# Re-timing of the per-slot side jobs on the tensor, scalar, vector and Pool engines, with some matmul jobs split into pieces

A Trainium2 kernel in raw Bass, reviewed for correctness before it was run.

## The reference

~~~python
import numpy as np
import jax
import jax.numpy as jnp
def _softmax(x, axis=-1):
    return jax.nn.softmax(x, axis=axis)
def _gelu(x):
    return jax.nn.gelu(x, approximate=True)
def _silu(x):
    return jax.nn.silu(x)
def _sigmoid(x):
    return jax.nn.sigmoid(x)
def _layernorm(x, axis=-1, eps=1e-05):
    m = jnp.mean(x, axis=axis, keepdims=True)
    v = jnp.var(x, axis=axis, keepdims=True)
    return (x - m) / jnp.sqrt(v + eps)
def _scatter_add(tgt, idx, src, axis=0):
    return tgt.at[idx].add(src)
def _segment_sum(src, seg, n):
    return jax.ops.segment_sum(src, seg, n)
kernel_name = 'mk_adj_resnorm_d1_adj_r2_607cfe'
def setup_inputs(seed: int=0):
    np.random.seed(seed)
    _w = jnp.asarray
    def _rec_inputs():
        import jax
        import jax.numpy as jnp
        _gk = jax.random.key(seed)
        x = -0.0002928 + 1 * jax.random.normal(jax.random.fold_in(_gk, 1), (16, 512, 256), jnp.float32)
        _a = jax.random.bernoulli(jax.random.fold_in(_gk, 2), 0.0078125, (16, 512, 512))
        _a = jnp.logical_or(_a, jnp.eye(512, dtype=bool))
        adj = _a.astype(jnp.int32)
        return (x, adj)
    x, adj = _rec_inputs()
    def _L0_gnn_setup():
        import jax, jax.numpy as jnp
        import numpy as np
        B, N, D = (8, 512, 256)
        NH = 8
        DK = D // NH
        key = jax.random.key(seed)
        ks = jax.random.split(key, 6)
        x = jax.random.normal(ks[0], (B, N, D), dtype=jnp.float32)
        adj = jax.random.randint(ks[1], (B, N, N), 0, 2, dtype=jnp.int32)
        adj = jnp.maximum(adj, jnp.eye(N, dtype=jnp.int32)[None])
        s = 1.0 / np.sqrt(D)
        Wq = jax.random.normal(ks[2], (D, D), dtype=jnp.float32) * s
        Wk = jax.random.normal(ks[3], (D, D), dtype=jnp.float32) * s
        Wv = jax.random.normal(ks[4], (D, D), dtype=jnp.float32) * s
        Wo = jax.random.normal(ks[5], (D, D), dtype=jnp.float32) * s
        return {'x': x, 'adj': adj, 'Wq': Wq, 'Wk': Wk, 'Wv': Wv, 'Wo': Wo}
    _L0_gnn_all = _L0_gnn_setup()
    _L0_gnn_in = {k: v for k, v in _L0_gnn_all.items() if k in ('Wq', 'Wk', 'Wv', 'Wo')}
    del _L0_gnn_all
    return {'x': x, 'adj': adj, 'L0_gnn_Wq': _L0_gnn_in['Wq'], 'L0_gnn_Wk': _L0_gnn_in['Wk'], 'L0_gnn_Wv': _L0_gnn_in['Wv'], 'L0_gnn_Wo': _L0_gnn_in['Wo']}
def reference(x, adj, L0_gnn_Wq, L0_gnn_Wk, L0_gnn_Wv, L0_gnn_Wo):
    import jax
    import jax.numpy as jnp
    def _L0_gnn_ref(x, adj, Wq, Wk, Wv, Wo):
        import jax, jax.numpy as jnp
        import numpy as np
        B, N, D = (8, 512, 256)
        NH = 8
        DK = D // NH
        b, n, d = x.shape
        sqrt_dk = jnp.asarray(np.sqrt(DK), dtype=x.dtype)
        def heads(t):
            return t.reshape(b, n, NH, DK).transpose(0, 2, 1, 3)
        q = heads(x @ Wq)
        k = heads(x @ Wk)
        v = heads(x @ Wv)
        scores = jnp.einsum('bhnd,bhmd->bhnm', q, k) / sqrt_dk
        mask = adj.astype(bool)[:, None]
        scores = jnp.where(mask, scores, -jnp.inf)
        attn = jax.nn.softmax(scores, axis=-1)
        out = jnp.einsum('bhnm,bhmd->bhnd', attn, v)
        out = out.transpose(0, 2, 1, 3).reshape(b, n, d)
        return jax.nn.relu(out) @ Wo
    x = _layernorm(x + _L0_gnn_ref(x, adj, L0_gnn_Wq, L0_gnn_Wk, L0_gnn_Wv, L0_gnn_Wo), axis=-1)
    return x
_drawn_inputs = setup_inputs
def setup_inputs(seed=0):
    import zlib
    import numpy as np
    out = dict(_drawn_inputs(seed))
    spreads = {}
    factors = {}
    for name, (base, spread) in spreads.items():
        noise = np.random.default_rng([zlib.crc32(name.encode()), seed]).standard_normal(out[name].shape)
        drawn = base * np.exp(spread * noise) if base else spread * noise
        out[name] = jnp.asarray(drawn.astype(out[name].dtype))
    for name, factor in factors.items():
        out[name] = (out[name] * factor).astype(out[name].dtype)
    return out
~~~

## The kernel before

This version passed the check below.

~~~python
from contextlib import ExitStack
import concourse.bass as bass
from concourse import mybir
F32 = mybir.dt.float32
F32R = mybir.dt.float32r
BF16 = mybir.dt.bfloat16
I32 = mybir.dt.int32
ALU = mybir.AluOpType
ACT = mybir.ActivationFunctionType
B, N, D, H = 16, 512, 256, 8
DK = D // H
P = 128
NT = N // P
KT = D // P
HG = P // DK
G = H // HG
TILES = H * NT
ROWS = 3 * DK
SCALE = 1.0 / float(DK) ** 0.5
MASKED = -1.0e30
EPS = 1e-5
PACKS = 6 * 16
SEEDED = (0, 1, 2, 3)
AHEAD = 2
ST_BANKS = 3
FIRST, LAST = -3, B
LOOP_FROM, LOOP_TO = 2, B - 4
class Batch:
    def __init__(self, off, j=None, low=0):
        self.off, self.j, self.low = off, j, low
    def plus(self, n):
        return Batch(self.off + n, self.j, self.low)
    @property
    def parity(self):
        return self.off % 2
    @property
    def exists(self):
        return self.j is not None or 0 <= self.off < B
    def count(self, per_batch, k):
        if self.j is None:
            return self.off * per_batch + k
        assert 2 * self.low * per_batch + self.off * per_batch + k > 0
        return self.j * (2 * per_batch) + (self.off * per_batch + k)
    def count_of_parity(self, per_batch, k):
        if self.j is None:
            return (self.off // 2) * per_batch + k
        assert (self.low + self.off // 2) * per_batch + k > 0
        return self.j * per_batch + ((self.off // 2) * per_batch + k)
    @property
    def index(self):
        return self.off if self.j is None else self.j * 2 + self.off
def wait(eng, sem, value):
    if not isinstance(value, int) or value > 0:
        eng.wait_ge(sem, value)
def wait_apart(eng, sem, value, passed):
    if not isinstance(value, int) or value > 0:
        eng.wait_ge(sem, value).then_inc(passed, 1)
def run_periods(eng, period):
    for b in range(FIRST, LOOP_FROM):
        period(Batch(b))
    with eng.Fori(LOOP_FROM // 2, LOOP_TO // 2) as j:
        for off in range(2):
            period(Batch(off, j, LOOP_FROM // 2))
    for b in range(LOOP_TO, LAST + 1):
        period(Batch(b))
SHORT = [
    (0, 1, "x_t", 0, 2), (0, 3, "x_t", 1, 2),
    (1, 1, "max_t", 1, 0), (1, 2, "den", 1, -1), (1, 3, "qk", 0, 2),
    (2, 3, "qk", 1, 2),
    (3, 1, "qk", 2, 2), (3, 3, "qk", 3, 2),
    (4, 1, "out", 0, -1), (4, 3, "out", 1, -1),
    (5, 1, "max_t", 0, 1), (5, 2, "den", 0, 0), (5, 3, "mask_t", 0, 1),
    (6, 1, "mask_t", 1, 1),
    (7, 1, "v", 0, 1), (7, 3, "v", 1, 1),
]
def graph_attention(nc, x, adj, wq, wk, wv, wo, out):
    with ExitStack() as ctx:
        def sb(name, shape, dt):
            return ctx.enter_context(nc.sbuf_tensor(name, shape, dt))
        def psum(name):
            return ctx.enter_context(nc.psum_tensor(name, [P, 512], F32))
        def sem(name):
            return ctx.enter_context(nc.semaphore(name))
        w_sb = {n: sb(f"w_{n}", [P, KT, D], F32) for n in "qkvo"}
        ident = sb("ident", [P, P], F32)
        ident_bf = sb("ident_bf", [P, P], BF16)
        ones = sb("ones", [P, DK], F32)
        minus_half = sb("minus_half", [P, NT], F32)
        x_in = sb("x_in", [P, NT, D], F32)
        adj_in = sb("adj_in", [P, NT // 2, N], I32)
        y = sb("y", [P, NT, D], F32)
        mask = [sb(f"mask{p}", [P, NT, N], BF16) for p in range(2)]
        mask_t = [sb(f"mask_t{p}", [P, NT, N], BF16) for p in range(2)]
        x_t = [sb(f"x_t{p}", [P, KT, N], F32) for p in range(2)]
        hi = [[sb(f"hi_{n}{g}", [P, N], F32R) for g in range(G)] for n in "qk"]
        lo = [[sb(f"lo_{n}{g}", [P, N], F32R) for g in range(G)] for n in "qk"]
        q_pack = [sb(f"q_pack{p}", [P, H, N], F32R) for p in range(2)]
        k_pack = [sb(f"k_pack{p}", [P, H, N], F32R) for p in range(2)]
        v_sb = [sb(f"v_sb{p}", [P, NT, D], F32) for p in range(2)]
        row_max = [sb(f"row_max{p}", [P, NT, H], F32) for p in range(2)]
        neg_max = sb("neg_max", [HG, N], F32R)
        probs_t = sb("probs_t", [P, H - 1, NT, N], F32)
        probs_sum = sb("probs_sum", [P, HG, N], F32)
        inv_den = sb("inv_den", [P, N], F32)
        attn_t = [sb(f"attn_t{g}", [P, N], F32) for g in range(G)]
        stats = sb("stats", [P, NT, 6], F32)
        mean_var = sb("mean_var", [P, NT, 2], F32)
        var_eps = sb("var_eps", [P, NT], F32)
        rstd = sb("rstd", [P, NT], F32)
        ps_s = [psum(f"ps_s{i}") for i in range(2)]
        ps_st = [psum(f"ps_st{i}") for i in range(ST_BANKS)]
        ps_pv = psum("ps_pv")
        ps_short = [psum(f"ps_short{i}") for i in range(2)]
        w_loaded = sem("w_loaded")
        x_loaded = sem("x_loaded")
        adj_loaded = sem("adj_loaded")
        residual_loaded = sem("residual_loaded")
        packs_laid = [[sem(f"packs_laid{p}{g}") for g in range(G)] for p in range(2)]
        max_laid = [[sem(f"max_laid{p}{g}") for g in range(G)] for p in range(2)]
        out_stored = sem("out_stored")
        bits_set = sem("bits_set")
        x_t_ready = sem("x_t_ready")
        qk_ready = sem("qk_ready")
        max_t_ready = sem("max_t_ready")
        mask_t_ready = sem("mask_t_ready")
        v_ready = sem("v_ready")
        out_ready = sem("out_ready")
        scores_ready = sem("scores_ready")
        scores_t_ready = sem("scores_t_ready")
        den_ready = sem("den_ready")
        pv_ready = sem("pv_ready")
        mask_seeded = sem("mask_seeded")
        x_t_copied = sem("x_t_copied")
        hi_copied = sem("hi_copied")
        max_copied = sem("max_copied")
        mask_t_copied = sem("mask_t_copied")
        v_copied = sem("v_copied")
        probs_ready = sem("probs_ready")
        consts_made = sem("consts_made")
        mask_made = sem("mask_made")
        lo_copied = sem("lo_copied")
        max_done = sem("max_done")
        inv_den_made = sem("inv_den_made")
        attn_ready = sem("attn_ready")
        residual_added = sem("residual_added")
        stats_made = sem("stats_made")
        mean_var_made = sem("mean_var_made")
        var_eps_made = sem("var_eps_made")
        normed = sem("normed")
        dve_passed = sem("dve_passed")
        sp_passed = sem("sp_passed")
        zeroed = sem("zeroed")
        idents_made = sem("idents_made")
        partly_summed = sem("partly_summed")
        probs_summed = sem("probs_summed")
        rstd_made = sem("rstd_made")
        def buffer_of(h):
            return h if h < H - 1 else HG - 1
        def bank_before(n):
            return n - ST_BANKS if n >= ST_BANKS else (TILES - 1 - (TILES - 1 - n) % ST_BANKS) - TILES
        x_v = x.rearrange("b (t p) d -> b p t d", p=P)
        adj_v = adj.rearrange("b (t p) m -> b p t m", p=P)
        out_v = out.rearrange("b (t p) d -> b p t d", p=P)
        SHORT_READ = {"x_t": (x_t_copied, 2), "qk": (lo_copied, 4), "max_t": (max_copied, 2),
                      "mask_t": (mask_t_copied, 2), "v": (v_copied, 2), "out": (residual_added, 2),
                      "den": (inv_den_made, 2 * NT)}
        def wait_short_bank(eng, b, i):
            while True:
                i -= 2
                if i < 0:
                    b, i = b.plus(-1), i + len(SHORT)
                if b.j is None and b.off < FIRST:
                    return
                _, _, job, part, rel = SHORT[i]
                if b.plus(rel).exists:
                    s, per = SHORT_READ[job]
                    each = NT if job == "den" else 1
                    wait(eng, s, b.plus(rel).count(per, each * (part + 1)))
                    return
        block = ctx.enter_context(nc.Block())
        @block.sync
        def _(sp):
            for n, w in zip("qkvo", (wq, wk, wv, wo)):
                sp.dma_start(w_sb[n][:, :, :], w.rearrange("(k p) n -> p k n", p=P)).then_inc(w_loaded, 16)
            def lay_out(b, prev, g):
                wait_apart(sp, lo_copied, b.count(4, 2 * g + 2), sp_passed)
                if prev.exists:
                    wait(sp, scores_t_ready, prev.count(TILES, NT * HG * (g + 1)))
                for pack, srcs in ((q_pack, (hi[0], lo[0], hi[0])), (k_pack, (hi[1], hi[1], lo[1]))):
                    for c, src in enumerate(srcs):
                        sp.dma_start(pack[b.parity][c * DK:(c + 1) * DK, g * HG:(g + 1) * HG, :].bitcast(F32),
                                     src[g][:, :].bitcast(F32)).then_inc(packs_laid[b.parity][g], 16)
            def load_adj(b, half):
                wait_apart(sp, mask_made, b.count(2, half), sp_passed)
                sp.dma_start(adj_in[:, :, :], adj_v[b.index, :, 2 * half:2 * half + 2, :]).then_inc(adj_loaded, 16)
            def period(b):
                nx, pk, last = b.plus(3), b.plus(2), b.plus(-1)
                if nx.exists:
                    wait_apart(sp, x_t_ready, nx.count(2, 0), sp_passed)
                    sp.dma_start(x_in[:, :, :], x_v[nx.index]).then_inc(x_loaded, 16)
                if last.exists:
                    wait_apart(sp, out_stored, last.count(16, 0), sp_passed)
                    sp.dma_start(y[:, :, :], x_v[last.index]).then_inc(residual_loaded, 16)
                if pk.exists:
                    load_adj(pk, 1)
                    lay_out(pk, b, 0)
                if nx.exists:
                    load_adj(nx, 0)
                if last.exists:
                    wait_apart(sp, normed, last.count(1, 1), sp_passed)
                    sp.dma_start(out_v[last.index], y[:, :, :]).then_inc(out_stored, 16)
                if pk.exists:
                    lay_out(pk, b, 1)
            run_periods(sp, period)
            sp.wait_ge(out_stored, 16 * B)
        @block.tensor
        def _(pe):
            pe.wait_ge(idents_made, 2)
            pe.wait_ge(consts_made, 1)
            pe.wait_ge(w_loaded, 64)
            for bank in ps_st:
                for t in range(NT):
                    mm = pe.matmul(bank[:, t * P:(t + 1) * P], ident_bf[:, :], ident_bf[:, :], start=(t == 0),
                                   stop=(t == NT - 1), skip_group_check=True)
            mm.then_inc(bits_set, 1)
            def scores(b, h, t):
                if h % HG == 0 and t == 0:
                    wait(pe, packs_laid[b.parity][h // HG], b.count_of_parity(PACKS, PACKS))
                wait(pe, max_done, b.count(TILES, NT * h + t - 1))
                pe.matmul(ps_s[t % 2][:, :], q_pack[b.parity][0:ROWS, h, t * P:(t + 1) * P],
                          k_pack[b.parity][0:ROWS, h, :], start=True, stop=True).then_inc(scores_ready, 1)
            def scores_transposed(b, h, t):
                if h % HG == 0 and t == 0:
                    wait(pe, max_laid[b.parity][h // HG], b.count_of_parity(16, 16))
                bank, seeded = ps_st[(NT * h + t) % ST_BANKS], t in SEEDED
                if seeded:
                    pe.wait_ge(mask_seeded, b.count(len(SEEDED) * H, len(SEEDED) * h + SEEDED.index(t) + 1))
                else:
                    if h == 0:
                        pe.wait_ge(mask_t_copied, b.count(2, 2))
                    wait(pe, probs_ready, b.count(TILES, bank_before(NT * h + t) + 1))
                mm = pe.matmul(bank[:, :], k_pack[b.parity][0:ROWS + 1, h, t * P:(t + 1) * P],
                               q_pack[b.parity][0:ROWS + 1, h, :], start=not seeded, stop=seeded, skip_group_check=True)
                if not seeded:
                    mm = pe.matmul(bank[:, :], ident_bf[:, :], mask_t[b.parity][:, t, :], start=False, stop=True,
                                   skip_group_check=True)
                mm.then_inc(scores_t_ready, 1)
            def probs_times_v(b, g, t):
                if t == 0:
                    wait(pe, probs_ready, b.count(TILES, NT * HG * (g + 1)))
                    wait(pe, v_copied, b.count(2, 2))
                    wait(pe, attn_ready, b.count(2, g))
                for i in range(HG):
                    h = g * HG + i
                    mm = pe.matmul(ps_pv[i * DK:(i + 1) * DK, :], v_sb[b.parity][:, t, h * DK:(h + 1) * DK],
                                   probs_t[:, buffer_of(h), t, :], start=(t == 0), stop=(t == NT - 1))
                if t == NT - 1:
                    mm.then_inc(pv_ready, 1)
            def denominators(b, g, bank):
                wait(pe, probs_summed, b.count(H, HG * (g + 1)))
                for i in range(HG):
                    mm = pe.matmul(bank[i * DK:(i + 1) * DK, :], ones[:, :], probs_sum[:, i, :],
                                   start=True, stop=True)
                mm.then_inc(den_ready, 1)
            def x_transposed(b, k, bank):
                pe.wait_ge(x_loaded, b.count(16, 16))
                for t in range(NT):
                    mm = pe.transpose(bank[:, t * P:(t + 1) * P], x_in[:, t, k * P:(k + 1) * P], ident[:, :])
                mm.then_inc(x_t_ready, 1)
            def project_qk(b, u, bank):
                wait(pe, x_t_copied, b.count(2, 2))
                g = u // 2
                for k in range(KT):
                    mm = pe.matmul(bank[:, :], w_sb["qk"[u % 2]][:, k, g * P:(g + 1) * P], x_t[b.parity][:, k, :],
                                   start=(k == 0), stop=(k == KT - 1))
                mm.then_inc(qk_ready, 1)
            def project_v(b, u, bank):
                for t in (2 * u, 2 * u + 1):
                    for k in range(KT):
                        mm = pe.matmul(bank[:, (t % 2) * D:(t % 2 + 1) * D], x_t[b.parity][:, k, t * P:(t + 1) * P],
                                       w_sb["v"][:, k, :], start=(k == 0), stop=(k == KT - 1))
                mm.then_inc(v_ready, 1)
            def max_transposed(b, g, bank):
                wait(pe, max_done, b.count(TILES, NT * HG * (g + 1)))
                for t in range(NT):
                    mm = pe.transpose(bank[0:HG, t * P:(t + 1) * P], row_max[b.parity][:, t, g * HG:(g + 1) * HG],
                                      ident[:, :])
                mm.then_inc(max_t_ready, 1)
            def mask_transposed(b, u, bank):
                wait(pe, mask_made, b.count(2, 2))
                half = bank[:, :].bitcast(BF16)
                for mt in (2 * u, 2 * u + 1):
                    for t in range(NT):
                        at = (mt % 2) * N + t * P
                        mm = pe.transpose(half[:, at:at + P], mask[b.parity][:, t, mt * P:(mt + 1) * P], ident_bf[:, :])
                mm.then_inc(mask_t_ready, 1)
            def project_out(b, u, bank):
                wait(pe, attn_ready, b.count(2, 2))
                for t in (2 * u, 2 * u + 1):
                    for g in range(G):
                        mm = pe.matmul(bank[:, (t % 2) * D:(t % 2 + 1) * D], attn_t[g][:, t * P:(t + 1) * P],
                                       w_sb["o"][:, g, :], start=(g == 0), stop=(g == G - 1))
                mm.then_inc(out_ready, 1)
            jobs = {"x_t": x_transposed, "qk": project_qk, "v": project_v, "max_t": max_transposed,
                    "mask_t": mask_transposed, "out": project_out, "den": denominators}
            def period(b):
                for h in range(H):
                    for t in range(NT):
                        if b.exists:
                            scores_transposed(b, h, t)
                        if b.plus(1).exists:
                            scores(b.plus(1), h, t)
                        for i, (slot, after, job, part, rel) in enumerate(SHORT):
                            if (slot, after) == (h, t) and b.plus(rel).exists:
                                wait_short_bank(pe, b, i)
                                jobs[job](b.plus(rel), part, ps_short[i % 2])
                        if t == 2:
                            for slot, pb, g in ((1, b.plus(-1), 1), (5, b, 0)):
                                if pb.exists and h == slot:
                                    probs_times_v(pb, g, 0)
                                    probs_times_v(pb, g, 1)
                                if pb.exists and h == slot + 1:
                                    probs_times_v(pb, g, 2)
                                    probs_times_v(pb, g, 3)
            run_periods(pe, period)
        @block.scalar
        def _(act):
            def probs(b, h, t):
                if t == 0 and h in (0, HG - 1, H - 1):
                    wait(act, pv_ready, b.count(2, {0: -1, HG - 1: 0, H - 1: 1}[h]))
                act.wait_ge(scores_t_ready, b.count(TILES, NT * h + t + 1))
                act.activation(probs_t[:, buffer_of(h), t, :], ps_st[(NT * h + t) % ST_BANKS][:, :], ACT.Exp,
                               scale=SCALE).then_inc(probs_ready, 1)
            def seed(b, n):
                if n % NT in SEEDED:
                    if n == 0:
                        act.wait_ge(bits_set, 1)
                        act.wait_ge(mask_t_copied, b.count(2, 2))
                    wait(act, probs_ready, b.count(TILES, bank_before(n) + 1))
                    act.copy(ps_st[n % ST_BANKS][:, :], mask_t[b.parity][:, n % NT, :]).then_inc(mask_seeded, 1)
            def copy_x_t(b, k, bank):
                wait(act, v_ready, b.count(2, -2))
                act.wait_ge(x_t_ready, b.count(2, k + 1))
                act.copy(x_t[b.parity][:, k, :], bank[:, :]).then_inc(x_t_copied, 1)
            def copy_hi(b, u, bank):
                g, prev = u // 2, b.plus(-1)
                wait(act, packs_laid[prev.parity][g], prev.count_of_parity(PACKS, PACKS))
                act.wait_ge(qk_ready, b.count(4, u + 1))
                act.copy(hi[u % 2][g][:, :], bank[:, :]).then_inc(hi_copied, 1)
            def copy_v(b, u, bank):
                wait(act, pv_ready, b.count(2, -2))
                act.wait_ge(v_ready, b.count(2, u + 1))
                act.copy(v_sb[b.parity][:, 2 * u:2 * u + 2, :],
                         bank[:, :].rearrange("p (t d) -> p t d", t=2)).then_inc(v_copied, 1)
            def copy_max(b, g, bank):
                if g == 1:
                    act.wait_ge(max_laid[b.parity][0], b.count_of_parity(16, 16))
                elif b.plus(-1).exists:
                    act.wait_ge(max_laid[b.plus(-1).parity][1], b.plus(-1).count_of_parity(16, 16))
                act.wait_ge(max_t_ready, b.count(2, g + 1))
                act.mul(neg_max[:, :], bank[0:HG, :], -1.0).then_inc(max_copied, 1)
            def copy_mask_t(b, u, bank):
                wait(act, scores_t_ready, b.count(TILES, -TILES))
                act.wait_ge(mask_t_ready, b.count(2, u + 1))
                act.copy(mask_t[b.parity][:, 2 * u:2 * u + 2, :],
                         bank[:, :].bitcast(BF16).rearrange("p (t n) -> p t n", t=2)).then_inc(mask_t_copied, 1)
            def lay_out_max(b, g):
                act.wait_ge(max_copied, b.count(2, g + 1))
                act.dma_start(q_pack[b.parity][ROWS:ROWS + 1, g * HG:(g + 1) * HG, :].bitcast(F32),
                              neg_max[:, :].bitcast(F32)).then_inc(max_laid[b.parity][g], 16)
            jobs = {"x_t": copy_x_t, "qk": copy_hi, "v": copy_v, "max_t": copy_max, "mask_t": copy_mask_t}
            def period(b):
                for h in range(H):
                    for t in range(NT):
                        if b.exists:
                            n = NT * h + t
                            probs(b, h, t)
                            if n + AHEAD < TILES:
                                seed(b, n + AHEAD)
                        if (h, t) == (1, 3) and b.exists:
                            lay_out_max(b, 1)
                        if (h, t) == (5, 3) and b.plus(1).exists:
                            lay_out_max(b.plus(1), 0)
                        for i, (slot, after, job, part, rel) in enumerate(SHORT):
                            if (slot, after) == (h, t) and b.plus(rel).exists and job in jobs:
                                jobs[job](b.plus(rel), part, ps_short[i % 2])
                        if b.plus(1).exists and NT * h + t >= TILES - AHEAD:
                            seed(b.plus(1), NT * h + t + AHEAD - TILES)
            run_periods(act, period)
        @block.vector
        def _(dve):
            for p in range(2):
                dve.memset(k_pack[p][ROWS:P, :, :].bitcast(F32), 1.0)
            dve.memset(minus_half[:, :], -0.5)
            dve.memset(ones[:, :], 1.0).then_inc(consts_made, 1)
            def maximum(b, h, t):
                if h == 0 and t == 0:
                    wait(dve, max_t_ready, b.count(2, -2))
                    dve.wait_ge(mask_made, b.count(2, 2))
                wait_apart(dve, scores_ready, b.count(TILES, NT * h + t + 1), dve_passed)
                dve.tensor_tensor_reduce(ps_s[t % 2][:, :], ps_s[t % 2][:, :], mask[b.parity][:, t, :], 1.0, -3.0e38,
                                         ALU.add, ALU.max, row_max[b.parity][:, t, h:h + 1]).then_inc(max_done, 1)
            def make_mask(b, half):
                if half == 0:
                    wait(dve, mask_t_ready, b.count(2, -2))
                dve.wait_ge(adj_loaded, b.count(32, 16 * half + 16))
                dve.tensor_scalar(mask[b.parity][:, 2 * half:2 * half + 2, :], adj_in[:, :, :], 0, MASKED,
                                  ALU.is_equal, ALU.mult).then_inc(mask_made, 1)
            def copy_lo(b, u, bank):
                dve.wait_ge(hi_copied, b.count(4, u + 1))
                dve.tensor_tensor(lo[u % 2][u // 2][:, :], bank[:, :], hi[u % 2][u // 2][:, :].bitcast(F32),
                                  ALU.subtract).then_inc(lo_copied, 1)
            def normalise(b, g):
                dve.wait_ge(pv_ready, b.count(2, g + 1))
                wait(dve, out_ready, b.count(2, 0))
                dve.wait_ge(inv_den_made, b.count(2 * NT, NT * (g + 1)))
                dve.scalar_tensor_tensor(out=attn_t[g][:, :], in0=ps_pv[:, :], scalar=0.0, in1=inv_den[:, :],
                                         op0=ALU.max, op1=ALU.mult).then_inc(attn_ready, 1)
            def invert(b, g, piece, bank):
                if piece == 0:
                    dve.wait_ge(den_ready, b.count(2, g + 1))
                    wait(dve, attn_ready, b.count(2, g))
                at = slice(piece * P, (piece + 1) * P)
                dve.reciprocal(inv_den[:, at], bank[:, at]).then_inc(inv_den_made, 1)
            def add_residual(b, u, bank):
                dve.wait_ge(residual_loaded, b.count(16, 16))
                dve.wait_ge(out_ready, b.count(2, u + 1))
                rows = y[:, 2 * u:2 * u + 2, :].rearrange("p t d -> p (t d)")
                dve.tensor_tensor(rows, bank[:, :], rows, ALU.add).then_inc(residual_added, 1)
            def statistics(b, t):
                dve.wait_ge(residual_added, b.count(2, t // 2 + 1))
                dve.bn_stats(stats[:, t, :], y[:, t, :]).then_inc(stats_made, 1)
            def mean_and_variance(b):
                wait_apart(dve, stats_made, b.count(NT, NT), dve_passed)
                for t in range(NT):
                    ins = dve.bn_aggr(mean_var[:, t, :], stats[:, t, :])
                ins.then_inc(mean_var_made, 1)
                dve.wait_ge(mean_var_made, b.count(1, 1))
                dve.tensor_scalar(var_eps[:, :], mean_var[:, :, 1], EPS, None, ALU.add).then_inc(var_eps_made, 1)
            def normalise_rows(b):
                dve.wait_ge(rstd_made, b.count(1, 1))
                for t in range(NT):
                    ins = dve.tensor_scalar(y[:, t, :], y[:, t, :], mean_var[:, t, 0:1],
                                            rstd[:, t:t + 1], ALU.subtract, ALU.mult)
                ins.then_inc(normed, 1)
            jobs = {"qk": copy_lo, "out": add_residual}
            def period(b):
                last = b.plus(-1)
                for h in range(H):
                    for t in range(NT):
                        if b.plus(1).exists:
                            maximum(b.plus(1), h, t)
                        if h in (1, 3) and t == 2 and b.plus(2).exists:
                            make_mask(b.plus(2), h // 2)
                        for slot, pb, g in ((1, last, 1), (5, b, 0)):
                            for piece, at in enumerate(((slot, 2), (slot, 3), (slot + 1, 0), (slot + 1, 0))):
                                if pb.exists and (h, t) == at:
                                    invert(pb, g, piece, ps_short[SHORT.index((slot, 2, "den", g, -g)) % 2])
                            if pb.exists and (h, t) == (slot + 2, 0):
                                normalise(pb, g)
                        if h == 5 and last.exists:
                            statistics(last, t)
                        if (h, t) == (6, 0) and last.exists:
                            mean_and_variance(last)
                        if (h, t) == (7, 2) and last.exists:
                            normalise_rows(last)
                        for i, (slot, after, job, part, rel) in enumerate(SHORT):
                            if (slot, after) == (h, t) and b.plus(rel).exists and job in jobs:
                                jobs[job](b.plus(rel), part, ps_short[i % 2])
            run_periods(dve, period)
        @block.gpsimd
        def _(pool):
            for n, idt in enumerate((ident, ident_bf)):
                pool.memset(idt[:, :], 0.0).then_inc(zeroed, 1)
                pool.wait_ge(zeroed, n + 1)
                pool.affine_select(out=idt[:, :], in_=idt[:, :], compare_op=ALU.not_equal, fill=1.0, base=0,
                                   pattern=[[-1, P]], channel_multiplier=1).then_inc(idents_made, 1)
            pool.wait_ge(consts_made, 1)
            def sum_probs(b, h):
                g, i = h // HG, h % HG
                if i == 0:
                    wait(pool, den_ready, b.count(2, g))
                pool.wait_ge(probs_ready, b.count(TILES, NT * (h + 1)))
                total, part = probs_sum[:, i, :], probs_t[:, buffer_of(h), :, :]
                pool.tensor_tensor(total, part[:, 0, :], part[:, 1, :], ALU.add).then_inc(partly_summed, 1)
                pool.wait_ge(partly_summed, b.count(2 * H, 2 * h + 1))
                pool.tensor_tensor(total, total, part[:, 2, :], ALU.add).then_inc(partly_summed, 1)
                pool.wait_ge(partly_summed, b.count(2 * H, 2 * h + 2))
                pool.tensor_tensor(total, total, part[:, 3, :], ALU.add).then_inc(probs_summed, 1)
            def period(b):
                last = b.plus(-1)
                for h in range(H):
                    if b.exists:
                        sum_probs(b, h)
                    if h == 5 and last.exists:
                        pool.wait_ge(var_eps_made, last.count(1, 1))
                        pool.tensor_tensor(rstd[:, :], var_eps[:, :], minus_half[:, :], ALU.pow).then_inc(rstd_made, 1)
            run_periods(pool, period)
def kernel(x, adj, L0_gnn_Wq, L0_gnn_Wk, L0_gnn_Wv, L0_gnn_Wo):
    import numpy as np
    import concourse.bacc as bacc
    from concourse.bass_utils import run_bass_kernel_spmd
    nc = bacc.Bacc("TRN2", target_bir_lowering=False, num_devices=1)
    arrays = {"in_x": x, "in_adj": adj, "in_wq": L0_gnn_Wq, "in_wk": L0_gnn_Wk, "in_wv": L0_gnn_Wv, "in_wo": L0_gnn_Wo}
    for name in ("in_wq", "in_wk"):
        arrays[name] = np.asarray(arrays[name]).reshape(D, G, HG, DK).transpose(0, 1, 3, 2).reshape(D, D)
    arrays = {name: np.ascontiguousarray(a) for name, a in arrays.items()}
    ins = [nc.dram_tensor(name, a.shape, mybir.dt.from_np(a.dtype), kind="ExternalInput").ap()
           for name, a in arrays.items()]
    out = nc.dram_tensor("out", (B, N, D), F32, kind="ExternalOutput").ap()
    graph_attention(nc, *ins, out)
    result = run_bass_kernel_spmd(nc, [arrays], core_ids=[0])
    return result.results[0]["out"]
~~~

## The change

Each period has 32 score slots, and the change gives the tensor engine exactly one side job per slot, listed in `EXTRA`, so that its extra work is spread evenly between the score matmuls. The Q/K, V and output projections are cut into two pieces and the probabilities-times-V product into four, one per slot. `SHORT` is now derived from that list and still drives the two-bank rotation. `SCALAR_EXTRA` and `VECTOR_EXTRA` place the matching evacuations and normalisation steps at the slot where their input should be ready, and Pool computes `rstd` one head earlier.

~~~diff
--- before.py
+++ after.py
@@ -62,18 +62,27 @@
         for off in range(2):
             period(Batch(off, j, LOOP_FROM // 2))
     for b in range(LOOP_TO, LAST + 1):
         period(Batch(b))
-SHORT = [
-    (0, 1, "x_t", 0, 2), (0, 3, "x_t", 1, 2),
-    (1, 1, "max_t", 1, 0), (1, 2, "den", 1, -1), (1, 3, "qk", 0, 2),
-    (2, 3, "qk", 1, 2),
-    (3, 1, "qk", 2, 2), (3, 3, "qk", 3, 2),
-    (4, 1, "out", 0, -1), (4, 3, "out", 1, -1),
-    (5, 1, "max_t", 0, 1), (5, 2, "den", 0, 0), (5, 3, "mask_t", 0, 1),
-    (6, 1, "mask_t", 1, 1),
-    (7, 1, "v", 0, 1), (7, 3, "v", 1, 1),
+EXTRA = [
+    ("x_t", 0, 0, 2), ("x_t", 1, 0, 2), ("mask_t", 0, 0, 1), ("max_t", 1, 0, 0),
+    ("pv", 1, 0, -1), ("den", 1, 0, -1), ("pv", 1, 1, -1), ("pv", 1, 2, -1),
+    ("pv", 1, 3, -1), ("qk", 0, 0, 2), ("qk", 0, 1, 2), ("mask_t", 1, 0, 1),
+    ("qk", 1, 0, 2), ("qk", 1, 1, 2), ("v", 0, 0, 1), ("v", 0, 1, 1),
+    ("out", 0, 0, -1), ("out", 0, 1, -1), ("out", 1, 0, -1), ("out", 1, 1, -1),
+    ("pv", 0, 0, 0), ("den", 0, 0, 0), ("pv", 0, 1, 0), ("pv", 0, 2, 0),
+    ("pv", 0, 3, 0), ("max_t", 0, 0, 1), ("v", 1, 0, 1), ("v", 1, 1, 1),
+    ("qk", 2, 0, 2), ("qk", 2, 1, 2), ("qk", 3, 0, 2), ("qk", 3, 1, 2),
 ]
+SHORT = [(job, part, rel) for job, part, piece, rel in EXTRA if job != "pv" and piece == 0]
+SCALAR_EXTRA = {0: ("x_t", 0, 2), 1: ("x_t", 1, 2), 2: ("mask_t", 0, 1), 3: ("max_t", 1, 0), 4: ("lay_max", 1, 0),
+                10: ("qk", 0, 2), 11: ("mask_t", 1, 1), 13: ("qk", 1, 2), 15: ("v", 0, 1), 25: ("max_t", 0, 1),
+                26: ("lay_max", 0, 1), 27: ("v", 1, 1), 29: ("qk", 2, 2), 31: ("qk", 3, 2)}
+VECTOR_EXTRA = [(2, "mask", 0, 2), (6, "inv", (1, 0), -1), (7, "inv", (1, 1), -1), (8, "inv", (1, 2), -1),
+                (9, "inv", (1, 3), -1), (10, "attn", 1, -1), (11, "qk", 0, 2), (14, "qk", 1, 2), (15, "mask", 1, 2),
+                (18, "out", 0, -1), (19, "stats", 0, -1), (20, "out", 1, -1), (21, "stats", 1, -1),
+                (22, "mean", 0, -1), (22, "inv", (0, 0), 0), (23, "inv", (0, 1), 0), (24, "inv", (0, 2), 0),
+                (25, "inv", (0, 3), 0), (26, "attn", 0, 0), (28, "rows", 0, -1), (30, "qk", 2, 2), (31, "qk", 3, 2)]
 def graph_attention(nc, x, adj, wq, wk, wv, wo, out):
     with ExitStack() as ctx:
         def sb(name, shape, dt):
             return ctx.enter_context(nc.sbuf_tensor(name, shape, dt))
@@ -163,16 +172,18 @@
         out_v = out.rearrange("b (t p) d -> b p t d", p=P)
         SHORT_READ = {"x_t": (x_t_copied, 2), "qk": (lo_copied, 4), "max_t": (max_copied, 2),
                       "mask_t": (mask_t_copied, 2), "v": (v_copied, 2), "out": (residual_added, 2),
                       "den": (inv_den_made, 2 * NT)}
+        def bank_of(job, part):
+            return ps_short[[(j, p) for j, p, _ in SHORT].index((job, part)) % 2]
         def wait_short_bank(eng, b, i):
             while True:
                 i -= 2
                 if i < 0:
                     b, i = b.plus(-1), i + len(SHORT)
                 if b.j is None and b.off < FIRST:
                     return
-                _, _, job, part, rel = SHORT[i]
+                job, part, rel = SHORT[i]
                 if b.plus(rel).exists:
                     s, per = SHORT_READ[job]
                     each = NT if job == "den" else 1
                     wait(eng, s, b.plus(rel).count(per, each * (part + 1)))
@@ -255,53 +266,55 @@
                     mm = pe.matmul(ps_pv[i * DK:(i + 1) * DK, :], v_sb[b.parity][:, t, h * DK:(h + 1) * DK],
                                    probs_t[:, buffer_of(h), t, :], start=(t == 0), stop=(t == NT - 1))
                 if t == NT - 1:
                     mm.then_inc(pv_ready, 1)
-            def denominators(b, g, bank):
+            def denominators(b, g, _, bank):
                 wait(pe, probs_summed, b.count(H, HG * (g + 1)))
                 for i in range(HG):
                     mm = pe.matmul(bank[i * DK:(i + 1) * DK, :], ones[:, :], probs_sum[:, i, :],
                                    start=True, stop=True)
                 mm.then_inc(den_ready, 1)
-            def x_transposed(b, k, bank):
+            def x_transposed(b, k, _, bank):
                 pe.wait_ge(x_loaded, b.count(16, 16))
                 for t in range(NT):
                     mm = pe.transpose(bank[:, t * P:(t + 1) * P], x_in[:, t, k * P:(k + 1) * P], ident[:, :])
                 mm.then_inc(x_t_ready, 1)
-            def project_qk(b, u, bank):
+            def project_qk(b, u, k, bank):
                 wait(pe, x_t_copied, b.count(2, 2))
                 g = u // 2
+                mm = pe.matmul(bank[:, :], w_sb["qk"[u % 2]][:, k, g * P:(g + 1) * P], x_t[b.parity][:, k, :],
+                               start=(k == 0), stop=(k == KT - 1))
+                if k == KT - 1:
+                    mm.then_inc(qk_ready, 1)
+            def project_v(b, u, i, bank):
+                t = 2 * u + i
                 for k in range(KT):
-                    mm = pe.matmul(bank[:, :], w_sb["qk"[u % 2]][:, k, g * P:(g + 1) * P], x_t[b.parity][:, k, :],
-                                   start=(k == 0), stop=(k == KT - 1))
-                mm.then_inc(qk_ready, 1)
-            def project_v(b, u, bank):
-                for t in (2 * u, 2 * u + 1):
-                    for k in range(KT):
-                        mm = pe.matmul(bank[:, (t % 2) * D:(t % 2 + 1) * D], x_t[b.parity][:, k, t * P:(t + 1) * P],
-                                       w_sb["v"][:, k, :], start=(k == 0), stop=(k == KT - 1))
-                mm.then_inc(v_ready, 1)
-            def max_transposed(b, g, bank):
+                    mm = pe.matmul(bank[:, i * D:(i + 1) * D], x_t[b.parity][:, k, t * P:(t + 1) * P],
+                                   w_sb["v"][:, k, :], start=(k == 0), stop=(k == KT - 1))
+                if i == 1:
+                    mm.then_inc(v_ready, 1)
+            def max_transposed(b, g, _, bank):
                 wait(pe, max_done, b.count(TILES, NT * HG * (g + 1)))
                 for t in range(NT):
                     mm = pe.transpose(bank[0:HG, t * P:(t + 1) * P], row_max[b.parity][:, t, g * HG:(g + 1) * HG],
                                       ident[:, :])
                 mm.then_inc(max_t_ready, 1)
-            def mask_transposed(b, u, bank):
+            def mask_transposed(b, u, _, bank):
                 wait(pe, mask_made, b.count(2, 2))
                 half = bank[:, :].bitcast(BF16)
                 for mt in (2 * u, 2 * u + 1):
                     for t in range(NT):
                         at = (mt % 2) * N + t * P
                         mm = pe.transpose(half[:, at:at + P], mask[b.parity][:, t, mt * P:(mt + 1) * P], ident_bf[:, :])
                 mm.then_inc(mask_t_ready, 1)
-            def project_out(b, u, bank):
+            def project_out(b, u, i, bank):
                 wait(pe, attn_ready, b.count(2, 2))
-                for t in (2 * u, 2 * u + 1):
-                    for g in range(G):
-                        mm = pe.matmul(bank[:, (t % 2) * D:(t % 2 + 1) * D], attn_t[g][:, t * P:(t + 1) * P],
-                                       w_sb["o"][:, g, :], start=(g == 0), stop=(g == G - 1))
-                mm.then_inc(out_ready, 1)
+                t = 2 * u + i
+                for g in range(G):
+                    mm = pe.matmul(bank[:, i * D:(i + 1) * D], attn_t[g][:, t * P:(t + 1) * P],
+                                   w_sb["o"][:, g, :], start=(g == 0), stop=(g == G - 1))
+                if i == 1:
+                    mm.then_inc(out_ready, 1)
             jobs = {"x_t": x_transposed, "qk": project_qk, "v": project_v, "max_t": max_transposed,
                     "mask_t": mask_transposed, "out": project_out, "den": denominators}
             def period(b):
                 for h in range(H):
@@ -309,20 +322,15 @@
                         if b.exists:
                             scores_transposed(b, h, t)
                         if b.plus(1).exists:
                             scores(b.plus(1), h, t)
-                        for i, (slot, after, job, part, rel) in enumerate(SHORT):
-                            if (slot, after) == (h, t) and b.plus(rel).exists:
-                                wait_short_bank(pe, b, i)
-                                jobs[job](b.plus(rel), part, ps_short[i % 2])
-                        if t == 2:
-                            for slot, pb, g in ((1, b.plus(-1), 1), (5, b, 0)):
-                                if pb.exists and h == slot:
-                                    probs_times_v(pb, g, 0)
-                                    probs_times_v(pb, g, 1)
-                                if pb.exists and h == slot + 1:
-                                    probs_times_v(pb, g, 2)
-                                    probs_times_v(pb, g, 3)
+                        job, part, piece, rel = EXTRA[NT * h + t]
+                        if b.plus(rel).exists and job == "pv":
+                            probs_times_v(b.plus(rel), part, piece)
+                        elif b.plus(rel).exists:
+                            if piece == 0:
+                                wait_short_bank(pe, b, SHORT.index((job, part, rel)))
+                            jobs[job](b.plus(rel), part, piece, bank_of(job, part))
             run_periods(pe, period)
         @block.scalar
         def _(act):
             def probs(b, h, t):
@@ -363,28 +371,26 @@
                 wait(act, scores_t_ready, b.count(TILES, -TILES))
                 act.wait_ge(mask_t_ready, b.count(2, u + 1))
                 act.copy(mask_t[b.parity][:, 2 * u:2 * u + 2, :],
                          bank[:, :].bitcast(BF16).rearrange("p (t n) -> p t n", t=2)).then_inc(mask_t_copied, 1)
-            def lay_out_max(b, g):
+            def lay_out_max(b, g, _):
                 act.wait_ge(max_copied, b.count(2, g + 1))
                 act.dma_start(q_pack[b.parity][ROWS:ROWS + 1, g * HG:(g + 1) * HG, :].bitcast(F32),
                               neg_max[:, :].bitcast(F32)).then_inc(max_laid[b.parity][g], 16)
-            jobs = {"x_t": copy_x_t, "qk": copy_hi, "v": copy_v, "max_t": copy_max, "mask_t": copy_mask_t}
+            jobs = {"x_t": copy_x_t, "qk": copy_hi, "v": copy_v, "max_t": copy_max, "mask_t": copy_mask_t,
+                    "lay_max": lay_out_max}
             def period(b):
                 for h in range(H):
                     for t in range(NT):
                         if b.exists:
                             n = NT * h + t
                             probs(b, h, t)
                             if n + AHEAD < TILES:
                                 seed(b, n + AHEAD)
-                        if (h, t) == (1, 3) and b.exists:
-                            lay_out_max(b, 1)
-                        if (h, t) == (5, 3) and b.plus(1).exists:
-                            lay_out_max(b.plus(1), 0)
-                        for i, (slot, after, job, part, rel) in enumerate(SHORT):
-                            if (slot, after) == (h, t) and b.plus(rel).exists and job in jobs:
-                                jobs[job](b.plus(rel), part, ps_short[i % 2])
+                        if NT * h + t in SCALAR_EXTRA:
+                            job, part, rel = SCALAR_EXTRA[NT * h + t]
+                            if b.plus(rel).exists:
+                                jobs[job](b.plus(rel), part, bank_of(job, part) if job != "lay_max" else None)
                         if b.plus(1).exists and NT * h + t >= TILES - AHEAD:
                             seed(b.plus(1), NT * h + t + AHEAD - TILES)
             run_periods(act, period)
         @block.vector
@@ -405,9 +411,10 @@
                     wait(dve, mask_t_ready, b.count(2, -2))
                 dve.wait_ge(adj_loaded, b.count(32, 16 * half + 16))
                 dve.tensor_scalar(mask[b.parity][:, 2 * half:2 * half + 2, :], adj_in[:, :, :], 0, MASKED,
                                   ALU.is_equal, ALU.mult).then_inc(mask_made, 1)
-            def copy_lo(b, u, bank):
+            def copy_lo(b, u):
+                bank = bank_of("qk", u)
                 dve.wait_ge(hi_copied, b.count(4, u + 1))
                 dve.tensor_tensor(lo[u % 2][u // 2][:, :], bank[:, :], hi[u % 2][u // 2][:, :].bitcast(F32),
                                   ALU.subtract).then_inc(lo_copied, 1)
             def normalise(b, g):
@@ -415,59 +422,48 @@
                 wait(dve, out_ready, b.count(2, 0))
                 dve.wait_ge(inv_den_made, b.count(2 * NT, NT * (g + 1)))
                 dve.scalar_tensor_tensor(out=attn_t[g][:, :], in0=ps_pv[:, :], scalar=0.0, in1=inv_den[:, :],
                                          op0=ALU.max, op1=ALU.mult).then_inc(attn_ready, 1)
-            def invert(b, g, piece, bank):
+            def invert(b, part):
+                g, piece = part
+                bank = bank_of("den", g)
                 if piece == 0:
                     dve.wait_ge(den_ready, b.count(2, g + 1))
                     wait(dve, attn_ready, b.count(2, g))
                 at = slice(piece * P, (piece + 1) * P)
                 dve.reciprocal(inv_den[:, at], bank[:, at]).then_inc(inv_den_made, 1)
-            def add_residual(b, u, bank):
+            def add_residual(b, u):
                 dve.wait_ge(residual_loaded, b.count(16, 16))
                 dve.wait_ge(out_ready, b.count(2, u + 1))
                 rows = y[:, 2 * u:2 * u + 2, :].rearrange("p t d -> p (t d)")
-                dve.tensor_tensor(rows, bank[:, :], rows, ALU.add).then_inc(residual_added, 1)
-            def statistics(b, t):
-                dve.wait_ge(residual_added, b.count(2, t // 2 + 1))
-                dve.bn_stats(stats[:, t, :], y[:, t, :]).then_inc(stats_made, 1)
-            def mean_and_variance(b):
+                dve.tensor_tensor(rows, bank_of("out", u)[:, :], rows, ALU.add).then_inc(residual_added, 1)
+            def statistics(b, u):
+                dve.wait_ge(residual_added, b.count(2, u + 1))
+                for t in (2 * u, 2 * u + 1):
+                    dve.bn_stats(stats[:, t, :], y[:, t, :]).then_inc(stats_made, 1)
+            def mean_and_variance(b, _):
                 wait_apart(dve, stats_made, b.count(NT, NT), dve_passed)
                 for t in range(NT):
                     ins = dve.bn_aggr(mean_var[:, t, :], stats[:, t, :])
                 ins.then_inc(mean_var_made, 1)
                 dve.wait_ge(mean_var_made, b.count(1, 1))
                 dve.tensor_scalar(var_eps[:, :], mean_var[:, :, 1], EPS, None, ALU.add).then_inc(var_eps_made, 1)
-            def normalise_rows(b):
+            def normalise_rows(b, _):
                 dve.wait_ge(rstd_made, b.count(1, 1))
                 for t in range(NT):
                     ins = dve.tensor_scalar(y[:, t, :], y[:, t, :], mean_var[:, t, 0:1],
                                             rstd[:, t:t + 1], ALU.subtract, ALU.mult)
                 ins.then_inc(normed, 1)
-            jobs = {"qk": copy_lo, "out": add_residual}
+            jobs = {"mask": make_mask, "inv": invert, "attn": normalise, "qk": copy_lo, "out": add_residual,
+                    "stats": statistics, "mean": mean_and_variance, "rows": normalise_rows}
             def period(b):
-                last = b.plus(-1)
                 for h in range(H):
                     for t in range(NT):
                         if b.plus(1).exists:
                             maximum(b.plus(1), h, t)
-                        if h in (1, 3) and t == 2 and b.plus(2).exists:
-                            make_mask(b.plus(2), h // 2)
-                        for slot, pb, g in ((1, last, 1), (5, b, 0)):
-                            for piece, at in enumerate(((slot, 2), (slot, 3), (slot + 1, 0), (slot + 1, 0))):
-                                if pb.exists and (h, t) == at:
-                                    invert(pb, g, piece, ps_short[SHORT.index((slot, 2, "den", g, -g)) % 2])
-                            if pb.exists and (h, t) == (slot + 2, 0):
-                                normalise(pb, g)
-                        if h == 5 and last.exists:
-                            statistics(last, t)
-                        if (h, t) == (6, 0) and last.exists:
-                            mean_and_variance(last)
-                        if (h, t) == (7, 2) and last.exists:
-                            normalise_rows(last)
-                        for i, (slot, after, job, part, rel) in enumerate(SHORT):
-                            if (slot, after) == (h, t) and b.plus(rel).exists and job in jobs:
-                                jobs[job](b.plus(rel), part, ps_short[i % 2])
+                        for after, job, part, rel in VECTOR_EXTRA:
+                            if after == NT * h + t and b.plus(rel).exists:
+                                jobs[job](b.plus(rel), part)
             run_periods(dve, period)
         @block.gpsimd
         def _(pool):
             for n, idt in enumerate((ident, ident_bf)):
@@ -491,9 +487,9 @@
                 last = b.plus(-1)
                 for h in range(H):
                     if b.exists:
                         sum_probs(b, h)
-                    if h == 5 and last.exists:
+                    if h == 4 and last.exists:
                         pool.wait_ge(var_eps_made, last.count(1, 1))
                         pool.tensor_tensor(rstd[:, :], var_eps[:, :], minus_half[:, :], ALU.pow).then_inc(rstd_made, 1)
             run_periods(pool, period)
 def kernel(x, adj, L0_gnn_Wq, L0_gnn_Wk, L0_gnn_Wv, L0_gnn_Wo):
~~~

## The check

The check is the build for the chip, then a run in the instruction-level simulator with its race detector on. The run must end, and the outputs must be finite and agree with the reference within bounds. The ways it can end:

A. it passes
B. a data race: two accesses to the same memory (SBUF, PSUM or DRAM) that nothing orders, a PSUM bank conflict among them
C. a semaphore race: a wait that different increments can meet, or an increment or clear that is not ordered with a wait and can change what the wait sees
D. deadlock or hang: instructions wait on each other for ever, whether the build finds the cycle, the simulator stops, or the run times out
E. NaN or inf turns up in an output or on the way
F. wrong values: finite, but they differ from the reference by more than the check allows
G. a read of memory that was never written or still holds another tile's data, or an access out of bounds
H. the build refuses the kernel: no space, an operand or instruction that the hardware rules do not allow, or a check of the builder such as low-precision accumulation
I. the chip stops the program with an error

## The review, before the run

Notation: period b, slot n = 4h+t. The score work of a slot comes first, then the extras; only the scalar engine's seeds for the next batch, in slots 30 and 31, come after the extras.

**Coupling between engines.** PE slot n needs the seed that ACT makes in slot n-2. It also needs `max_done` n-1, which is DVE's maximum of slot n-2. ACT and DVE slot n need PE's score work of slot n. A PE extra may therefore wait on ACT or DVE extras of slots up to n, and an ACT or DVE extra may wait on PE extras of slots up to n.

**`ps_short` banks.** The derived `SHORT` has 16 entries, so parity survives the period wrap, and every engine uses `bank_of`. `wait_short_bank` runs at piece 0 and waits for the reader of entry i-2. PE slot against the releasing extra:
- mask_t0, 2: ACT 0. max_t1, 3: ACT 1. den1, 5: ACT 2. qk0, 9: ACT 3.
- mask_t1, 11: DVE 9, the fourth `invert`. qk1, 12: DVE 11, which needs ACT 10 and PE 10.
- v0, 14: ACT 11. out0, 16: DVE 14. out1, 18: ACT 15. den0, 21: DVE 18.
- max_t0, 25: DVE 20. v1, 26: DVE 25. qk2, 28: ACT 25. qk3, 30: ACT 27.
- x_t0 and x_t1 wait on DVE 30 and 31 of the period before.

None points forward. No other job enters a bank between two pieces of a split job. At the edges the loop steps back to an existing entry: den1 of batch 15 lands on out1 of batch 14.

**Split groups.** `project_qk` keeps `start=(k == 0)` and increments `qk_ready` only at k=1. `project_v` and `project_out` increment at i=1, so two per batch remain. The second half's start clears bits of a finished group only. `ps_pv` stays open across slots, but nothing else writes it.

**`probs_t` reuse.** Pool also reads these buffers, and here `pv_ready` implies the Pool sums. The denominators job now sits between pv pieces 0 and 1. It waits `probs_summed`, and the increment comes at piece 3, so PE order still carries it. ACT's waits at h = 0, 3 and 7 need 2b-1, 2b and 2b+1, met by PE slot 24 of the last period, slot 8 and slot 24.

**Other SBUF reuse.**
- `mask_t` is written much earlier (ACT 2 and 11), under `scores_t_ready` ≥ 32b, so batch b-1's scores are done. Current seeds read the other parity.
- `mask` at DVE 2 waits `mask_t_ready` ≥ 2(b+1), all through batch b.
- `v_sb` at ACT 15 waits `pv_ready` ≥ 2b, reached at PE 8.
- `x_t` waits `v_ready` ≥ 2(b+1), reached at PE 27 of the last period.
- `attn_t[0]` at DVE 26 needs `out_ready` 2b, reached at PE 19. `inv_den` piece 0 waits the previous `attn_ready`.
- `hi`, `lo`, packs and `neg_max` keep their waits and order.

**Counts.** `statistics` makes two `bn_stats` per call at slots 19 and 21, four increments, matching `b.count(NT, NT)`. `inv_den_made` gets four per group, eight per batch. Batches and parts stay ordered within each semaphore. The smallest loop value is `out_ready` at off -1: 4-2 = 2, so the assertion holds.

**Pool and SP.** The least trustworthy place is `if h == 4 and last.exists`, since Pool now stalls before `sum_probs(b, 5)`. It needs `var_eps_made` from DVE 22, hence PE 21, hence `probs_summed` 8b+4. That is head 3, already issued by Pool. Head 4 needs `den_ready` 2b+1, also PE 21. DVE 28 then gets `rstd_made`. There is no cycle.

SP needs, in order, PE 1, the old store, DVE 2, DVE 14 with PE 15, DVE 15, DVE 28 and DVE 31. DVE 15 needs only SP's third step and DVE 18 its second.

**Calls and numerics.** All signatures match the new argument lists, and `lay_max` skips `bank_of`. No five-field use of `SHORT` remains. The arithmetic and accumulation order are unchanged.

Chances: A 89%, B 4%, C 1%, D 3%, E 0.5%, F 1%, G 0.5%, H 0.7%, I 0.3%.
Forecast: A

## The result

The version passed the check.

## Which parts matter

Each of these was run through the same check:

- the change without its part at lines 289 to 367 (from `def mask_transposed(b, u, bank):`) of the kernel before: was refused by the build ("ValueError: not enough values to unpack (expected 5, got 3) /   line 227, in graph_attention: @block.tensor /   line 337, in _: run_periods(pe, period)")

## Why

The run passed with the race detector on, so in that run no wait stayed unmet and no access was found unordered. The reading below explains why, in slots n = 4h+t of period b.

**The two side-job banks.** `SHORT` is now built from `EXTRA` and has 16 entries: x_t0, x_t1, mask_t0, max_t1, den1, qk0, mask_t1, qk1, v0, out0, out1, den0, max_t0, v1, qk2, qk3. All engines find their bank with `bank_of`, so writer and reader agree. Before piece 0 of a job the tensor engine calls `wait_short_bank(pe, b, SHORT.index((job, part, rel)))`, which waits for the reader of the entry two places back.

Each releasing step stands in an earlier slot. The tightest are qk1 at slot 12, released by the Vector engine at 11, and v1 at slot 26, released by the fourth `invert` at 25.

A small slip would break this (not run). Put that fourth `invert` at slot 27 and the `attn` step, which waits for it, behind it. The tensor engine stands at its slot 26 extra, waiting for `inv_den_made`. The Vector engine, before its slot 27 extras, stands at the maximum of slot 27, waiting for `scores_ready`. The tensor engine issues that matmul only after its slot 26 extra, so neither moves.

**Split jobs.** `project_qk` increments `qk_ready` only under `if k == KT - 1`. `project_v` and `project_out` increment only under `if i == 1`. The totals per batch therefore stay four, two and two. An increment from both pieces would let `copy_hi`, for one, read half a sum (not run). In the V and output jobs, the second half's `start` meets a first half whose accumulation is finished. Only the written bits are cleared, so the first half's data stay.

**`probs_t` under two readers.** The scalar engine overwrites these buffers after a wait on `pv_ready`, while Pool also reads them. This is safe because `("den", 0, 0, 0)` stands at slot 21, between the first piece of probabilities-times-V and its last at slot 24. The tensor engine has thus waited on `probs_summed` before the matmul that raises `pv_ready`. The second group has the same order at slots 4 to 8. With the denominators after the last piece, `pv_ready` would no longer carry that proof (not run).

**Pool.** The new line is `if h == 4 and last.exists`. Pool there waits for `var_eps_made`, made at Vector slot 22. That slot's maximum needs the tensor engine past slot 21, where the denominators wait for `probs_summed` of head 3. Pool has already issued head 3. With `h == 2` in that line, Pool would wait before head 3, the tensor engine would wait at slot 21 for head 3, and the Vector engine could not reach `mean`: a deadlock (not run).

**Statistics.** Two calls, each issuing two `bn_stats`, make the four increments that `b.count(NT, NT)` expects.

**What the partial run shows.** Without the part at lines 289 to 367, the build stopped with "not enough values to unpack (expected 5, got 3)" in the tensor block. The old loop `for i, (slot, after, job, part, rel) in enumerate(SHORT)` was still there while `SHORT` had three fields. This proves that the table's new shape and its users must change together. It says nothing about slots or waits, because the build ended first.

The evidence does not show which slot margins were exercised, nor whether the new timing is faster.

## On a chip

A simulator pass leaves open how the slots fall on real engine timing, so whether the even spread saves any time is not shown. The scores still accumulate onto a mask that the scalar engine copies into PSUM; the Trainium skill's page "PSUM — Partial Sum Buffer" says that this adds only where the written bit is set, which the code arranges with its opening `ident_bf` matmuls and `start=not seeded`. The change does not touch that arrangement, and no chip run is shown.

## The review in hindsight

The forecast was right. The deciding step was the table of releases for `ps_short`, which gave each job's slot beside the slot of the reader that frees its bank and ended in "None points forward." The Pool trace, from `var_eps_made` back to `probs_summed` of head 3, closed another place where a cycle could have formed.

The line "No five-field use of `SHORT` remains" proved to matter: the run with one part left out failed on exactly such a use.

One rule was stated too loosely. The review lets a tensor extra wait on other engines' extras "of slots up to n", and lets those wait on tensor extras of slots up to n. Used together in the same slot, the two permissions could form a cycle. It did no harm, because every release in the list for the tensor engine is from an earlier slot.

## What to carry to other kernels

When side jobs are moved to new slots on several engines, list for each wait the slot of the waiter and the slot of the increment that frees it, and check that no chain comes back to its start. When one job is split into pieces, check that the increment stays on the last piece, or that the waits count the increments of all pieces, and that the bank wait stays on the first. When a shared table changes its shape, search every loop that unpacks it: the partial run here was refused by the build for one loop left in the old form.
